# A change to a kernel

A Trainium2 kernel in Tile for eight cores. Each change is traced through the code before it is run; then its result is given, and at the end why.

## The inputs

From the reference program:

~~~python
kernel_name = 'mk_decoder_postln_d1_seqx_r8_faa8b7'
~~~

The reference program's inputs, by name, type and shape, before any split over the cores:

~~~text
x: bfloat16 [8, 256, 128]
ctx_1024: bfloat16 [8, 256, 128]
L0_attn_ln_w: bfloat16 [128]
L0_attn_ln_b: bfloat16 [128]
L0_attn_W_in: bfloat16 [128, 580]
L0_attn_dt_bias: bfloat16 [4]
L0_attn_A_log: bfloat16 [4]
L0_attn_D: bfloat16 [4]
L0_attn_rms_w: bfloat16 [256]
L0_attn_W_out: bfloat16 [256, 128]
L0_xattn_Wq: bfloat16 [128, 128]
L0_xattn_bq: bfloat16 [128]
L0_xattn_Wk: bfloat16 [128, 128]
L0_xattn_bk: bfloat16 [128]
L0_xattn_Wv: bfloat16 [128, 128]
L0_xattn_bv: bfloat16 [128]
L0_xattn_Wo: bfloat16 [128, 128]
L0_xattn_bo: bfloat16 [128]
L0_ffn_gate_kernel: bfloat16 [128, 8]
L0_ffn_w0: bfloat16 [8, 128, 512]
L0_ffn_w1: bfloat16 [8, 128, 512]
L0_ffn_wo: bfloat16 [8, 512, 128]
~~~

## The kernel

This version passes the check below. Lines that stand in the diff are not repeated here, as marked.

~~~python
import numpy as np
import ml_dtypes
from concourse import bass, mybir
F32 = mybir.dt.float32
BF16 = mybir.dt.bfloat16
AF = mybir.ActivationFunctionType
ALU = mybir.AluOpType
PSUM = bass.MemoryType.PSUM
def input_shard_spec():
    return {
# ... lines 11 to 17 stand in the diff
    c[:, C_ID:C_ID + 128] = np.eye(128)
    c[:, C_SL:C_SL + 128] = i[:, None] > i[None, :]
    c[:, C_U:C_U + 128] = i[:, None] <= i[None, :]
    t = np.arange(256, dtype=np.float32)
    inv = (1.0 / 10000.0 ** (np.arange(0, 16, 2, dtype=np.float32) / 16.0)).astype(np.float32)
    ang = t[None, :] * inv[:, None]
    cos = np.ones((32, 256), np.float32)
    sin = np.zeros((32, 256), np.float32)
    cos[0:16:2] = np.cos(ang)
    cos[1:16:2] = np.cos(ang)
    sin[0:16:2] = -np.sin(ang)
    sin[1:16:2] = np.sin(ang)
    c[:, C_TB:C_TB + 256] = 0.5 * np.concatenate([cos, sin, cos, sin], 0)
# ... lines 31 to 36 stand in the diff
    V, S, G, T, SP = nc.vector, nc.scalar, nc.gpsimd, nc.tensor, nc.sync
    out = outs[0]
    ctab = nc.inline_tensor(_consts(), name="ktab")
    with tc.sbuf_pool(name="sb", bufs=1) as sb:
        def st(shape, dt, name):
# ... lines 42 to 90 stand in the diff
            SP.dma_start(out=w1[:, e2, :], in_=ins["L0_ffn_w1"][e2].rearrange("e d f -> d e f"))
            SP.dma_start(out=wo[:, e2], in_=ins["L0_ffn_wo"][e2].rearrange("e (p c) d -> p e c d", p=128))
# ... lines 93 to 123 stand in the diff
            for t in range(2):
                V.tensor_scalar(out=xn[:, t, :], in0=x_sb[:, t, :], scalar1=mv1[:, t, 0:1], scalar2=rs1[:, t:t + 1],
# ... lines 126 to 135 stand in the diff
            for t in range(2):
# ... lines 137 to 147 stand in the diff
            for t in range(2):
                T.matmul(xp[:, t, :], lhsT=hT[:, t * 128:(t + 1) * 128], rhs=WX[:, 256:512], start=True, stop=True)
            zp = ps([128, 2, 256], F32, "zp")
# ... lines 151 to 170 stand in the diff
            PBC = st([128, 2, 256], BF16, "PBC")
            V.scalar_tensor_tensor(out=PBC[:], in0=tb[:], scalar=1.0, in1=bcp[:], op0=ALU.add, op1=ALU.mult)
            V.tensor_tensor(out=PBC[:], in0=PBC[:], in1=cst[:, C_TB:C_TB + 512].rearrange("p (a b) -> p a b", a=2), op=ALU.mult)
            gp = ps([128, 3, 128], F32, "gp")
            T.matmul(gp[:, 0, :], lhsT=PBC[:, 0, 0:128], rhs=PBC[:, 1, 0:128], start=True, stop=True)
            T.matmul(gp[:, 1, :], lhsT=PBC[:, 0, 128:256], rhs=PBC[:, 1, 128:256], start=True, stop=True)
# ... lines 177 to 200 stand in the diff
            S.activation(out=tz[:], in_=zp[:], func=AF.Tanh, scale=0.5)
            sz = st([128, 2, 256], BF16, "sz")
# ... lines 203 to 217 stand in the diff
                    dst = yp[64 * (h % 2):64 * (h % 2) + 64, h // 2, :]
                    hs = slice(h * 64, h * 64 + 64)
                    T.matmul(dst, lhsT=Px[:, lt, hs], rhs=idD[:, h, :], start=True, stop=False)
                    if lt == 0:
                        T.matmul(dst, lhsT=Xc[:, 0, hs], rhs=M[:, 0, h, :], start=False, stop=True)
                    else:
                        T.matmul(dst, lhsT=Xc[:, 1, hs], rhs=M[:, 1, h, :], start=False, stop=False)
                        T.matmul(dst, lhsT=Xc[:, 0, hs], rhs=M[:, 2, h, :], start=False, stop=True)
                V.tensor_tensor(out=yz[:, lt], in0=sz[:, :, lt * 128:(lt + 1) * 128], in1=yp[:], op=ALU.mult)
                V.tensor_tensor(out=sq[:, lt], in0=yz[:, lt], in1=yz[:, lt], op=ALU.mult)
                op_ = ps([128, 132], F32, f"op{lt}")
                for c in range(2):
# ... lines 230 to 388 stand in the diff
~~~

## The check

Each version is built for the chip and then run in the instruction-level simulator with its race detector on. The run must end, and the outputs must be finite and agree with the reference within bounds. A version can fail by a data race, a semaphore race, a deadlock, NaN or inf, wrong values, a read of memory that it has not written, or a refusal by the build. The simulator fills memory that was never written with NaN and refuses most reads of bytes that still belong to an earlier tile. Tile gives a tile its slot at its first write; tiles of one tag take their slots in the order in which the code first writes them, while other ready work may be reordered; a deadlock over slots is found when the kernel is built.

## Change 1, to the kernel above

~~~diff
--- before.py
+++ after.py
@@ -11,7 +11,7 @@
         "x": (("core_a", "core_b", "hbm"), None, None),
         "ctx_1024": (("core_a", "core_b", "hbm"), None, None),
     }
-C_ID, C_SL, C_U, C_TB, C_TC, C_HM, C_END = 0, 128, 256, 384, 640, 896, 900
+C_ID, C_SL, C_U, C_TB, C_TC, C_HM, C_HB, C_END = 0, 128, 256, 384, 640, 896, 900, 916
 def _consts():
     c = np.zeros((128, C_END), np.float32)
     i = np.arange(128)
@@ -31,6 +31,7 @@
     c[:, C_TC:C_TC + 256] = 0.5 * np.concatenate([cos, cos, sin, sin], 0)
     for j in range(4):
         c[:, C_HM + j] = ((i // 8) % 4) == j
+    c[:, C_HB:C_HB + 16] = (i[:, None] // 8) == np.arange(16)[None, :]
     return c.astype(ml_dtypes.bfloat16)
 def kernel(tc, ins, outs):
     nc = tc.nc
@@ -42,49 +43,48 @@
             return sb.tile(shape, dt, name=name)
         x_sb = st([128, 2, 128], BF16, "x_sb")
         cst = st([128, C_END], BF16, "cst")
-        WX = st([128, 644], BF16, "WX")
+        WX = st([128, 580], BF16, "WX")
         lnw = st([128, 1], BF16, "lnw")
         lnb = st([128, 1], BF16, "lnb")
         dtb = st([1, 4], BF16, "dtb")
         alog = st([128, 4], BF16, "alog")
         dsk = st([128, 4], BF16, "dsk")
         ctx = st([128, 2, 128], BF16, "ctx")
-        wkr = st([128, 128], BF16, "wkr")
-        wqr = st([128, 128], BF16, "wqr")
-        wvr = st([128, 128], BF16, "wvr")
-        wor = st([128, 128], BF16, "wor")
+        wr = st([128, 4, 128], BF16, "wr")
         bq = st([128, 1], BF16, "bq")
         bk = st([128, 1], BF16, "bk")
         bv = st([1, 128], BF16, "bv")
         bo = st([1, 128], BF16, "bo")
+        boc = st([128, 1], BF16, "boc")
         rmsw = st([128, 2], BF16, "rmsw")
         wout = st([128, 2, 128], BF16, "wout")
         gate = st([128, 8], BF16, "gate")
         w0 = st([128, 8, 512], BF16, "w0")
         w1 = st([128, 8, 512], BF16, "w1")
         wo = st([128, 8, 4, 128], BF16, "wo")
-        def col(v, n=128):
+        def col(v):
             return v[:].rearrange("(p a) -> p a", a=1)
+        def row(v):
+            return v[:].rearrange("(a p) -> a p", a=1)
         SP.dma_start(out=x_sb[:], in_=ins["x"][0].rearrange("(t p) d -> p t d", p=128))
-        S.dma_start(out=cst[:], in_=ctab[:, :])
-        SP.dma_start(out=WX[:, 0:580], in_=ins["L0_attn_W_in"][:, :])
-        G.dma_start(out=lnw[:], in_=col(ins["L0_attn_ln_w"]))
-        G.dma_start(out=lnb[:], in_=col(ins["L0_attn_ln_b"]))
+        S.dma_start(out=WX[:], in_=ins["L0_attn_W_in"][:, :])
+        SP.dma_start(out=cst[:], in_=ctab[:, :])
         S.dma_start(out=alog[:], in_=ins["L0_attn_A_log"][:].partition_broadcast(128))
-        G.dma_start(out=dtb[:], in_=ins["L0_attn_dt_bias"][:].rearrange("(a p) -> a p", a=1))
-        G.dma_start(out=dsk[:], in_=ins["L0_attn_D"][:].partition_broadcast(128))
+        SP.dma_start(out=lnw[:], in_=col(ins["L0_attn_ln_w"]))
+        S.dma_start(out=lnb[:], in_=col(ins["L0_attn_ln_b"]))
+        SP.dma_start(out=dtb[:], in_=row(ins["L0_attn_dt_bias"]))
+        SP.dma_start(out=dsk[:], in_=ins["L0_attn_D"][:].partition_broadcast(128))
         SP.dma_start(out=ctx[:], in_=ins["ctx_1024"][0].rearrange("(t p) d -> p t d", p=128))
-        SP.dma_start(out=wkr[:], in_=ins["L0_xattn_Wk"][:, :])
-        SP.dma_start(out=wvr[:], in_=ins["L0_xattn_Wv"][:, :])
-        SP.dma_start(out=wqr[:], in_=ins["L0_xattn_Wq"][:, :])
+        for i, nm in enumerate(("Wk", "Wv", "Wq", "Wo")):
+            SP.dma_start(out=wr[:, i, :], in_=ins["L0_xattn_" + nm][:, :])
         SP.dma_start(out=wout[:], in_=ins["L0_attn_W_out"][:, :].rearrange("(c p) d -> p c d", p=128))
-        G.dma_start(out=rmsw[:], in_=ins["L0_attn_rms_w"][:].rearrange("(c p) -> p c", p=128))
-        G.dma_start(out=bk[:], in_=col(ins["L0_xattn_bk"]))
-        G.dma_start(out=bq[:], in_=col(ins["L0_xattn_bq"]))
-        G.dma_start(out=bv[:], in_=ins["L0_xattn_bv"][:].rearrange("(a p) -> a p", a=1))
-        G.dma_start(out=bo[:], in_=ins["L0_xattn_bo"][:].rearrange("(a p) -> a p", a=1))
-        SP.dma_start(out=wor[:], in_=ins["L0_xattn_Wo"][:, :])
+        SP.dma_start(out=rmsw[:], in_=ins["L0_attn_rms_w"][:].rearrange("(c p) -> p c", p=128))
+        SP.dma_start(out=bk[:], in_=col(ins["L0_xattn_bk"]))
+        SP.dma_start(out=bv[:], in_=row(ins["L0_xattn_bv"]))
+        SP.dma_start(out=bq[:], in_=col(ins["L0_xattn_bq"]))
         SP.dma_start(out=gate[:], in_=ins["L0_ffn_gate_kernel"][:, :])
+        SP.dma_start(out=bo[:], in_=row(ins["L0_xattn_bo"]))
+        SP.dma_start(out=boc[:], in_=col(ins["L0_xattn_bo"]))
         for q in range(4):
             e2 = slice(2 * q, 2 * q + 2)
             SP.dma_start(out=w0[:, e2, :], in_=ins["L0_ffn_w0"][e2].rearrange("e d f -> d e f"))
@@ -93,31 +93,59 @@
         ident = cst[:, C_ID:C_ID + 128]
         SLm = cst[:, C_SL:C_SL + 128]
         Um = cst[:, C_U:C_U + 128]
-        TBt = cst[:, C_TB:C_TB + 256]
-        TCt = cst[:, C_TC:C_TC + 256]
-        ones = st([128, 128], BF16, "ones")
-        V.memset(ones[:], 1.0)
         nhalf = st([128, 2], F32, "nhalf")
         V.memset(nhalf[:], -0.5)
         ebase = st([128, 4], F32, "ebase")
         V.memset(ebase[:], float(np.float32(np.e)))
+        ones = st([128, 128], BF16, "ones")
+        V.memset(ones[:], 1.0)
+        mean1 = st([128, 128], BF16, "mean1")
+        V.memset(mean1[:], 1.0 / 128)
+        warm = st([128, 1], F32, "warm")
+        S.activation(out=warm[:], in_=nhalf[:, 0:1], func=AF.Softplus)
+        Vx = st([128, 2, 4, 4, 32], BF16, "Vx")
+        Ox = st([128, 4, 32], BF16, "Ox")
+        G.memset(Vx[:], 0.0)
+        G.memset(Ox[:], 0.0)
+        for j in range(4):
+            G.memset(Ox[:, j, 8 * j:8 * j + 8], 1.0)
         def rsqrt2(dst, src):
             G.tensor_tensor(out=dst, in0=src, in1=nhalf[:, 0:dst.shape[1]], op=ALU.pow)
-        def ln_stats(src_of_t, eps, nm):
-            bst = st([128, 2, 6], F32, nm + "_st")
-            mv = st([128, 2, 2], F32, nm + "_mv")
-            ve = st([128, 2], F32, nm + "_ve")
-            rs = st([128, 2], F32, nm + "_rs")
-            for t in range(2):
-                V.bn_stats(out=bst[:, t, :], in_=src_of_t(t))
-                V.bn_aggr(out=mv[:, t, :], in_=bst[:, t, :])
-            V.tensor_scalar(out=ve[:], in0=mv[:, :, 1], scalar1=eps, scalar2=None, op0=ALU.add)
-            rsqrt2(rs[:], ve[:])
+        def rsqrt_eps(dst, src, eps):
+            V.tensor_scalar(out=dst, in0=src, scalar1=eps, scalar2=None, op0=ALU.add)
+            rsqrt2(dst, dst)
+        def ln1(src, eps, nm):
+            bst = st([128, 6], F32, nm + "_st")
+            mv = st([128, 2], F32, nm + "_mv")
+            rs = st([128, 1], F32, nm + "_rs")
+            V.bn_stats(out=bst[:], in_=src)
+            V.bn_aggr(out=mv[:], in_=bst[:])
+            rsqrt_eps(rs[:], mv[:, 1:2], eps)
             return mv, rs
+        def norm(dst, src, mv, rs):
+            V.tensor_scalar(out=dst, in0=src, scalar1=mv[:, 0:1], scalar2=rs[:], op0=ALU.subtract, op1=ALU.mult)
         with tc.psum_pool(name="pa", bufs=8) as pa:
             def ps(shape, dt=F32, name="p"):
                 return pa.tile(shape, dt, tag="p", name=name)
-            mv1, rs1 = ln_stats(lambda t: x_sb[:, t, :], 1e-6, "l1")
+            bst = st([128, 2, 6], F32, "l1_st")
+            mv1 = st([128, 2, 2], F32, "l1_mv")
+            rs1 = st([128, 2], F32, "l1_rs")
+            for t in range(2):
+                V.bn_stats(out=bst[:, t, :], in_=x_sb[:, t, :])
+                V.bn_aggr(out=mv1[:, t, :], in_=bst[:, t, :])
+            rsqrt_eps(rs1[:], mv1[:, :, 1], 1e-6)
+            b_lhs = st([128, 2, 128], BF16, "b_lhs")
+            for i in range(2):
+                wsl = WX[:, 512 + 32 * i:544 + 32 * i]
+                pr = wsl.rearrange("p (a b) -> p a b", b=2)
+                if i == 0:
+                    dst = b_lhs[:, 0, :].rearrange("p (r s k) -> p s r k", r=2, s=2)
+                else:
+                    dst = b_lhs[:, 1, :].rearrange("p (s r k) -> p s r k", r=2, s=2)
+                V.tensor_copy(out=dst[:, 0], in_=wsl.unsqueeze(1).to_broadcast([128, 2, 32]))
+                dsw = dst[:, 1].rearrange("p r (a b) -> p r a b", b=2)
+                for b in range(2):
+                    V.tensor_copy(out=dsw[:, :, :, b], in_=pr[:, :, 1 - b].unsqueeze(1).to_broadcast([128, 2, 16]))
             xn = st([128, 2, 128], BF16, "xn")
             hT = st([128, 256], BF16, "hT")
             hTp = ps([128, 256], BF16, "hTp")
@@ -126,10 +154,6 @@
                                 op0=ALU.subtract, op1=ALU.mult)
                 T.transpose(hTp[:, t * 128:(t + 1) * 128], xn[:, t, :], ident)
             V.tensor_scalar(out=hT[:], in0=hTp[:], scalar1=lnw[:], scalar2=lnb[:], op0=ALU.mult, op1=ALU.add)
-            pr = WX[:, 512:576].rearrange("p (a b) -> p a b", b=2)
-            sw = WX[:, 580:644].rearrange("p (a b) -> p a b", b=2)
-            G.tensor_copy(out=sw[:, :, 0], in_=pr[:, :, 1])
-            G.tensor_copy(out=sw[:, :, 1], in_=pr[:, :, 0])
             aneg = st([128, 4], F32, "aneg")
             G.tensor_tensor(out=aneg[:], in0=ebase[:], in1=alog[:], op=ALU.pow)
             dtp = ps([128, 2, 4], F32, "dtp")
@@ -137,11 +161,6 @@
                 T.matmul(dtp[:, t, :], lhsT=hT[:, t * 128:(t + 1) * 128], rhs=WX[:, 576:580], start=True, stop=False)
                 T.matmul(dtp[:, t, :], lhsT=ones[0:1, :], rhs=dtb[:], start=False, stop=True)
             bcp = ps([128, 2, 256], F32, "bcp")
-            quad = WX[:, 512:644]
-            b_lhs = st([128, 2, 128], BF16, "b_lhs")
-            for r in range(4):
-                G.tensor_copy(out=b_lhs[:, 0, r * 32:(r + 1) * 32], in_=WX[:, 512 + 68 * (r % 2):544 + 68 * (r % 2)])
-                G.tensor_copy(out=b_lhs[:, 1, r * 32:(r + 1) * 32], in_=WX[:, 544 + 68 * (r // 2):576 + 68 * (r // 2)])
             for i in range(2):
                 T.matmul(bcp[:, i, :], lhsT=b_lhs[:, i, :], rhs=hT[:], start=True, stop=True)
             xp = ps([128, 2, 256], F32, "xp")
@@ -151,20 +170,20 @@
             for c in range(2):
                 T.matmul(zp[:, c, :], lhsT=WX[:, c * 128:(c + 1) * 128], rhs=hT[:], start=True, stop=True)
             dt = st([128, 2, 4], F32, "dt")
-            S.activation(out=dt[:], in_=dtp[:], func=AF.Softplus)
-            a = st([128, 2, 4], F32, "a")
-            V.scalar_tensor_tensor(out=a[:], in0=dt[:], scalar=-1.0, in1=aneg[:].unsqueeze(1).to_broadcast([128, 2, 4]),
+            dti = S.activation(out=dt[:], in_=dtp[:], func=AF.Softplus)
+            ab = st([128, 2, 4], BF16, "ab")
+            V.scalar_tensor_tensor(out=ab[:], in0=dt[:], scalar=-1.0, in1=aneg[:].unsqueeze(1).to_broadcast([128, 2, 4]),
                                    op0=ALU.mult, op1=ALU.mult)
-            ab = st([128, 4], BF16, "ab")
-            V.tensor_copy(out=ab[:], in_=a[:, 0, :])
+            dth = st([128, 2, 4], F32, "dth")
+            V.tensor_scalar(out=dth[:], in0=dt[:], scalar1=0.5, scalar2=None, op0=ALU.mult)
             AU = st([128, 2, 4, 128], BF16, "AU")
             for t in range(2):
-                for h in range(4):
-                    V.tensor_scalar(out=AU[:, t, h, :], in0=Um, scalar1=a[:, t, h:h + 1], scalar2=None, op0=ALU.mult)
+                V.tensor_tensor(out=AU[:, t], in0=Um.unsqueeze(1).to_broadcast([128, 4, 128]),
+                                in1=ab[:, t, :].unsqueeze(2).to_broadcast([128, 4, 128]), op=ALU.mult)
             sg = [ps([128, 4, 128], F32, f"sg{i}") for i in range(3)]
             T.matmul(sg[0][:], lhsT=SLm, rhs=AU[:, 0], start=True, stop=True)
             T.matmul(sg[1][:], lhsT=SLm, rhs=AU[:, 1], start=True, stop=True)
-            T.matmul(sg[2][:], lhsT=SLm, rhs=ab[:].unsqueeze(2).to_broadcast([128, 4, 128]), start=True, stop=False)
+            T.matmul(sg[2][:], lhsT=SLm, rhs=ab[:, 0, :].unsqueeze(2).to_broadcast([128, 4, 128]), start=True, stop=False)
             T.matmul(sg[2][:], lhsT=ones[:], rhs=AU[:, 1], start=False, stop=True)
             tb = st([128, 2, 256], BF16, "tb")
             S.activation(out=tb[:], in_=bcp[:], func=AF.Tanh, scale=0.5)
@@ -177,24 +196,25 @@
             T.matmul(gp[:, 2, :], lhsT=PBC[:, 0, 0:128], rhs=PBC[:, 1, 128:256], start=True, stop=True)
             gs = st([128, 3, 128], BF16, "gs")
             V.tensor_tensor(out=gs[:, 0:2, :], in0=gp[:, 0:2, :], in1=Um.unsqueeze(1).to_broadcast([128, 2, 128]), op=ALU.mult)
-            V.tensor_copy(out=gs[:, 2, :], in_=gp[:, 2, :])
+            S.copy(out=gs[:, 2, :], in_=gp[:, 2, :])
             tx = st([128, 2, 256], BF16, "tx")
+            Px = st([128, 2, 256], BF16, "Px")
+            Xc = st([128, 2, 256], BF16, "Xc")
+            L = st([128, 3, 4, 128], BF16, "L")
+            M = st([128, 3, 4, 128], BF16, "M")
+            S.activation(out=L[:, 0], in_=sg[0][:], func=AF.Exp)
             S.activation(out=tx[:], in_=xp[:], func=AF.Tanh, scale=0.5)
-            Px = st([128, 2, 256], BF16, "Px")
+            V.tensor_tensor(out=M[:, 0], in0=L[:, 0], in1=gs[:, 0, :].unsqueeze(1).to_broadcast([128, 4, 128]), op=ALU.mult)
             V.scalar_tensor_tensor(out=Px[:], in0=tx[:], scalar=1.0, in1=xp[:], op0=ALU.add, op1=ALU.mult)
-            dth = st([128, 2, 4], F32, "dth")
-            V.tensor_scalar(out=dth[:], in0=dt[:], scalar1=0.5, scalar2=None, op0=ALU.mult)
-            Xc = st([128, 2, 256], BF16, "Xc")
-            V.tensor_tensor(out=Xc[:].rearrange("p t (h d) -> p (t h) d", h=4), in0=Px[:].rearrange("p t (h d) -> p (t h) d", h=4),
-                            in1=dth[:].rearrange("p t h -> p (t h)").unsqueeze(2).to_broadcast([128, 8, 64]), op=ALU.mult)
+            for t in range(2):
+                V.tensor_tensor(out=Xc[:, t].rearrange("p (h d) -> p h d", h=4), in0=Px[:, t].rearrange("p (h d) -> p h d", h=4),
+                                in1=dth[:, t, :].unsqueeze(2).to_broadcast([128, 4, 64]), op=ALU.mult)
             idD = st([128, 4, 128], BF16, "idD")
             dskf = st([128, 4], F32, "dskf")
             G.tensor_scalar(out=dskf[:], in0=dsk[:], scalar1=0.5, scalar2=None, op0=ALU.mult)
             for h in range(4):
-                G.tensor_scalar(out=idD[:, h, :], in0=ident, scalar1=dskf[:, h:h + 1], scalar2=None, op0=ALU.mult)
-            L = st([128, 3, 4, 128], BF16, "L")
-            M = st([128, 3, 4, 128], BF16, "M")
-            for i in range(3):
+                S.activation(out=idD[:, h, :], in_=ident, func=AF.Copy, scale=dskf[:, h:h + 1])
+            for i in (1, 2):
                 S.activation(out=L[:, i], in_=sg[i][:], func=AF.Exp)
                 V.tensor_tensor(out=M[:, i], in0=L[:, i], in1=gs[:, i, :].unsqueeze(1).to_broadcast([128, 4, 128]), op=ALU.mult)
             tz = st([128, 2, 256], BF16, "tz")
@@ -203,15 +223,18 @@
             V.scalar_tensor_tensor(out=sz[:], in0=tz[:], scalar=1.0, in1=zp[:], op0=ALU.add, op1=ALU.mult)
             woutw = st([128, 2, 128], BF16, "woutw")
             for c in range(2):
-                G.tensor_scalar(out=woutw[:, c, :], in0=wout[:, c, :], scalar1=rmsw[:, c:c + 1], scalar2=None, op0=ALU.mult)
+                G.tensor_scalar(out=woutw[:, c, :], in0=wout[:, c, :], scalar1=rmsw[:, c:c + 1], scalar2=16.0,
+                                op0=ALU.mult, op1=ALU.mult)
+            x2x = st([128, 2, 128], F32, "x2x")
+            S.activation(out=x2x[:], in_=x_sb[:], func=AF.Copy, scale=2.0)
             yz = st([128, 2, 2, 128], BF16, "yz")
             sq = st([128, 2, 2, 128], BF16, "sq")
             y1 = st([128, 2, 128], F32, "y1")
-            msq = st([128, 2], F32, "msq")
-            rr = st([128, 2], F32, "rr")
-            x2x = st([128, 2, 128], F32, "x2x")
-            G.tensor_scalar(out=x2x[:], in0=x_sb[:], scalar1=2.0, scalar2=None, op0=ALU.mult)
-            opss = []
+            x1b = st([128, 2, 128], BF16, "x1b")
+            x1T = st([128, 256], BF16, "x1T")
+            QT = st([128, 256], BF16, "QT")
+            wT = st([128, 4, 128], BF16, "wT")
+            mv2, rs2 = [None, None], [None, None]
             for lt in range(2):
                 yp = ps([128, 2, 128], F32, f"yp{lt}")
                 for h in range(4):
@@ -230,159 +253,171 @@
                     T.matmul(op_[:, 128:129], lhsT=sq[:, lt, c, :], rhs=ones[:, 0:1], start=(c == 0), stop=(c == 1))
                 for c in range(2):
                     T.matmul(op_[:, 0:128], lhsT=yz[:, lt, c, :], rhs=woutw[:, c, :], start=(c == 0), stop=(c == 1))
-                V.tensor_scalar(out=msq[:, lt:lt + 1], in0=op_[:, 128:129], scalar1=1.0 / 256, scalar2=4e-6, op0=ALU.mult, op1=ALU.add)
-                rsqrt2(rr[:, lt:lt + 1], msq[:, lt:lt + 1])
-                V.scalar_tensor_tensor(out=y1[:, lt, :], in0=op_[:, 0:128], scalar=rr[:, lt:lt + 1], in1=x2x[:, lt, :],
+                msq = st([128, 1], F32, f"msq{lt}")
+                rr = st([128, 1], F32, f"rr{lt}")
+                V.tensor_scalar(out=msq[:], in0=op_[:, 128:129], scalar1=4e-6 * 256, scalar2=None, op0=ALU.add)
+                rsqrt2(rr[:], msq[:])
+                V.scalar_tensor_tensor(out=y1[:, lt, :], in0=op_[:, 0:128], scalar=rr[:], in1=x2x[:, lt, :],
                                        op0=ALU.mult, op1=ALU.add)
-            mv2, rs2 = ln_stats(lambda t: y1[:, t, :], 1e-5, "l2")
-            x1b = st([128, 2, 128], BF16, "x1b")
-            x1f = st([128, 2, 128], F32, "x1f")
-            x1T = st([128, 256], BF16, "x1T")
-            x1Tp = ps([128, 256], BF16, "x1Tp")
-            for t in range(2):
-                V.tensor_scalar(out=x1b[:, t, :], in0=y1[:, t, :], scalar1=mv2[:, t, 0:1], scalar2=rs2[:, t:t + 1],
-                                op0=ALU.subtract, op1=ALU.mult)
-                T.transpose(x1Tp[:, t * 128:(t + 1) * 128], x1b[:, t, :], ident)
-            V.tensor_copy(out=x1T[:], in_=x1Tp[:])
-            for t in range(2):
-                G.tensor_scalar(out=x1f[:, t, :], in0=y1[:, t, :], scalar1=mv2[:, t, 0:1], scalar2=rs2[:, t:t + 1],
-                                op0=ALU.subtract, op1=ALU.mult)
-            wT = {}
-            for nm, src in (("k", wkr), ("v", wvr), ("q", wqr), ("o", wor)):
-                p = ps([128, 128], BF16, "wTp" + nm)
-                T.transpose(p[:], src[:], ident)
-                wT[nm] = st([128, 128], BF16, "wT" + nm)
-                V.tensor_copy(out=wT[nm][:], in_=p[:])
+                mv2[lt], rs2[lt] = ln1(y1[:, lt, :], 1e-5, f"l2{lt}")
+                norm(x1b[:, lt, :], y1[:, lt, :], mv2[lt], rs2[lt])
+                x1Tp = ps([128, 128], BF16, f"x1Tp{lt}")
+                tsl = slice(lt * 128, lt * 128 + 128)
+                T.transpose(x1Tp[:], x1b[:, lt, :], ident)
+                V.tensor_copy(out=x1T[:, tsl], in_=x1Tp[:])
+                qp = ps([128, 128], F32, f"qp{lt}")
+                T.matmul(qp[:], lhsT=wT[:, 2, :], rhs=x1T[:, tsl], start=True, stop=True)
+                V.tensor_scalar(out=QT[:, tsl], in0=qp[:], scalar1=bq[:], scalar2=None, op0=ALU.add)
+            wTp = ps([128, 4, 128], BF16, "wTp")
+            for i in range(4):
+                T.transpose(wTp[:, i, :], wr[:, i, :], ident)
+            S.copy(out=wT[:], in_=wTp[:])
             cTp = ps([128, 256], BF16, "cTp")
             cT = st([128, 256], BF16, "cT")
             for t in range(2):
                 T.transpose(cTp[:, t * 128:(t + 1) * 128], ctx[:, t, :], ident)
-            V.tensor_copy(out=cT[:], in_=cTp[:])
+            S.copy(out=cT[:], in_=cTp[:])
             kp = ps([128, 256], F32, "kp")
-            T.matmul(kp[:], lhsT=wT["k"][:], rhs=cT[:], start=True, stop=True)
-            kb = st([128, 256], BF16, "kb")
-            V.tensor_scalar(out=kb[:], in0=kp[:], scalar1=bk[:], scalar2=None, op0=ALU.add)
+            T.matmul(kp[:], lhsT=wT[:, 0, :], rhs=cT[:], start=True, stop=True)
+            hmf = st([128, 4], F32, "hmf")
+            G.tensor_copy(out=hmf[:], in_=cst[:, C_HM:C_HM + 4])
+            bkm = st([128, 4], F32, "bkm")
+            G.tensor_scalar(out=bkm[:], in0=hmf[:], scalar1=bk[:], scalar2=None, op0=ALU.mult)
             Kx = st([128, 4, 256], BF16, "Kx")
             for j in range(4):
-                V.tensor_scalar(out=Kx[:, j, :], in0=kb[:], scalar1=cst[:, C_HM + j:C_HM + j + 1], scalar2=None, op0=ALU.mult)
+                S.activation(out=Kx[:, j, :], in_=kp[:], func=AF.Identity, scale=hmf[:, j:j + 1], bias=bkm[:, j:j + 1])
             vp = ps([128, 2, 128], F32, "vp")
             for t in range(2):
-                T.matmul(vp[:, t, :], lhsT=cT[:, t * 128:(t + 1) * 128], rhs=wT["v"][:], start=True, stop=False)
+                T.matmul(vp[:, t, :], lhsT=cT[:, t * 128:(t + 1) * 128], rhs=wT[:, 1, :], start=True, stop=False)
                 T.matmul(vp[:, t, :], lhsT=ones[0:1, :], rhs=bv[:], start=False, stop=True)
-            Vx = st([128, 2, 4, 4, 32], BF16, "Vx")
-            Ox = st([128, 4, 32], BF16, "Ox")
-            G.memset(Vx[:], 0.0)
-            G.memset(Ox[:], 0.0)
+            vs = st([128, 2, 128], BF16, "vs")
+            S.copy(out=vs[:], in_=vp[:])
             for j in range(4):
-                G.memset(Ox[:, j, 8 * j:8 * j + 8], 1.0)
                 for t in range(2):
-                    V.tensor_copy(out=Vx[:, t, :, j, 8 * j:8 * j + 8],
-                                  in_=vp[:, t, :].rearrange("p (g j d) -> p g j d", g=4, j=4)[:, :, j, :])
-            qp = ps([128, 256], F32, "qp")
-            T.matmul(qp[:], lhsT=wT["q"][:], rhs=x1T[:], start=True, stop=True)
-            QT = st([128, 256], BF16, "QT")
-            V.tensor_scalar(out=QT[:], in0=qp[:], scalar1=bq[:], scalar2=None, op0=ALU.add)
-        OT = st([128, 256], BF16, "OT")
+                    G.tensor_copy(out=Vx[:, t, :, j, 8 * j:8 * j + 8],
+                                  in_=vs[:, t, :].rearrange("p (g j d) -> p g j d", g=4, j=4)[:, :, j, :])
+            identf = st([128, 128], F32, "identf")
+            G.tensor_copy(out=identf[:], in_=ident)
+            gmp = ps([128, 32], F32, "gmp")
+            T.matmul(gmp[:, 0:8], lhsT=mean1[:], rhs=gate[:], start=True, stop=True)
+            Gc = st([128, 8], F32, "Gc")
+            V.tensor_tensor(out=Gc[:], in0=gate[:], in1=gmp[:, 0:8], op=ALU.subtract)
+            Gcb = st([128, 8], BF16, "Gcb")
+            V.tensor_copy(out=Gcb[:], in_=Gc[:])
+            T.matmul(gmp[:, 8:16], lhsT=wr[:, 3, :], rhs=Gcb[:], start=True, stop=True)
+            WG = st([128, 8], BF16, "WG")
+            V.tensor_copy(out=WG[:], in_=gmp[:, 8:16])
+            lgx = st([128, 2, 8], F32, "lgx")
+            y1T = st([128, 2, 128], F32, "y1T")
+            for t in range(2):
+                y1Tp = ps([128, 128], F32, f"y1Tp{t}")
+                T.transpose(y1Tp[:], y1[:, t, :], identf[:])
+                V.tensor_copy(out=y1T[:, t, :], in_=y1Tp[:])
+                lgp = ps([128, 8], F32, f"lgp{t}")
+                T.matmul(lgp[:], lhsT=y1T[:, t, :], rhs=Gc[:], start=True, stop=True)
+                V.tensor_scalar(out=lgx[:, t, :], in0=lgp[:], scalar1=rs2[t][:], scalar2=None, op0=ALU.mult)
+        OT = st([128, 2, 128], BF16, "OT")
         isq8 = float(1.0 / np.sqrt(np.float32(8.0)))
         with tc.psum_pool(name="pb", bufs=1, reuse_waits="tile") as pb, tc.sbuf_pool(name="ptp", bufs=4) as ptp:
-            num = pb.tile([128, 256], F32, name="num")
-            den = pb.tile([128, 256], F32, name="den")
-            for j in range(4):
-                for gg in range(2):
-                    sp_ = pb.tile([128, 2, 2, 256], F32, tag="s", bufs=3, name="sp")
-                    for gi in range(2):
-                        g = 2 * gg + gi
-                        for kt in range(2):
-                            T.matmul(sp_[:, gi, kt, :], lhsT=Kx[32 * g:32 * g + 32, j, kt * 128:(kt + 1) * 128],
-                                     rhs=QT[32 * g:32 * g + 32, :], start=True, stop=True)
-                    pt = ptp.tile([128, 2, 2, 256], BF16, tag="pt", name="pt")
-                    S.activation(out=pt[:], in_=sp_[:], func=AF.Exp, scale=isq8)
-                    for kt in range(2):
-                        for gi in range(2):
-                            g = 2 * gg + gi
-                            fl = dict(start=(j == 0 and kt == 0), stop=(j == 3 and kt == 1))
-                            T.matmul(num[32 * g:32 * g + 32, :], lhsT=Vx[:, kt, g, j, :], rhs=pt[:, gi, kt, :],
-                                     tile_position=(0, 32 * g), **fl)
-                            T.matmul(den[32 * g:32 * g + 32, :], lhsT=Ox[:, j, :], rhs=pt[:, gi, kt, :],
-                                     tile_position=(0, 32 * g), **fl)
-            rden = st([128, 256], F32, "rden")
-            V.reciprocal(out=rden[:], in_=den[:])
-            V.tensor_tensor(out=OT[:], in0=rden[:], in1=num[:], op=ALU.mult)
-        with tc.psum_pool(name="pc", bufs=8, reuse_waits="tile") as pc, tc.sbuf_pool(name="mw", bufs=4) as mw:
-            def ps(shape, dt=F32, name="p"):
-                return pc.tile(shape, dt, tag="p", name=name)
-            y2 = st([128, 2, 128], F32, "y2")
-            ap_ = ps([128, 2, 128], F32, "ap")
-            for t in range(2):
-                T.matmul(ap_[:, t, :], lhsT=OT[:, t * 128:(t + 1) * 128], rhs=wT["o"][:], start=True, stop=False)
-                T.matmul(ap_[:, t, :], lhsT=ones[0:1, :], rhs=bo[:], start=False, stop=True)
-                V.tensor_tensor(out=y2[:, t, :], in0=x1f[:, t, :], in1=ap_[:, t, :], op=ALU.add)
-            mv3, rs3 = ln_stats(lambda t: y2[:, t, :], 1e-5, "l3")
-            x2f = st([128, 2, 128], F32, "x2f")
-            xhl = st([128, 2, 2, 128], BF16, "xhl")
-            xT = st([128, 2, 256], BF16, "xT")
-            xTp = ps([128, 2, 256], BF16, "xTp")
-            for t in range(2):
-                V.tensor_scalar(out=x2f[:, t, :], in0=y2[:, t, :], scalar1=mv3[:, t, 0:1], scalar2=rs3[:, t:t + 1],
-                                op0=ALU.subtract, op1=ALU.mult)
-                V.tensor_copy(out=xhl[:, 0, t, :], in_=x2f[:, t, :])
-                V.tensor_tensor(out=xhl[:, 1, t, :], in0=x2f[:, t, :], in1=xhl[:, 0, t, :], op=ALU.subtract)
-                for i in range(2):
-                    T.transpose(xTp[:, i, t * 128:(t + 1) * 128], xhl[:, i, t, :], ident)
-            V.tensor_copy(out=xT[:], in_=xTp[:])
-            lg = ps([128, 2, 8], F32, "lg")
-            lgs = st([128, 2, 8], F32, "lgs")
-            for t in range(2):
-                for i in range(2):
-                    T.matmul(lg[:, t, :], lhsT=xT[:, i, t * 128:(t + 1) * 128], rhs=gate[:], start=(i == 0), stop=(i == 1))
-            V.tensor_copy(out=lgs[:], in_=lg[:])
-            m8 = st([128, 2, 8], F32, "m8")
-            nb = st([128, 2], F32, "nb")
-            tg = st([128, 2, 8], F32, "tg")
-            mk = st([128, 2, 8], F32, "mk")
-            cb = st([128, 2, 8], BF16, "cb")
-            for t in range(2):
-                V.max(out=m8[:, t, :], in_=lgs[:, t, :])
-                V.tensor_scalar(out=nb[:, t:t + 1], in0=m8[:, t, 0:1], scalar1=m8[:, t, 1:2], scalar2=-0.5, op0=ALU.add, op1=ALU.mult)
-                S.activation(out=tg[:, t, :], in_=lgs[:, t, :], func=AF.Tanh, bias=nb[:, t:t + 1])
-                V.tensor_scalar(out=mk[:, t, :], in0=lgs[:, t, :], scalar1=m8[:, t, 1:2], scalar2=0.5, op0=ALU.is_ge, op1=ALU.mult)
-                V.scalar_tensor_tensor(out=cb[:, t, :], in0=tg[:, t, :], scalar=1.0, in1=mk[:, t, :], op0=ALU.add, op1=ALU.mult)
-            op = ps([128, 2, 128], F32, "moe")
-            T.matmul(op[:], lhsT=ident, rhs=xhl[:, 0], start=True, stop=False)
-            T.matmul(op[:], lhsT=ident, rhs=xhl[:, 1], start=False, stop=False)
-            for e in range(8):
-                cbp = ps([128, 256], F32, "cbp")
-                for t in range(2):
-                    T.matmul(cbp[:, t * 128:(t + 1) * 128], lhsT=cb[:, t, e:e + 1].to_broadcast([128, 128]), rhs=ident,
-                             start=True, stop=True)
-                xe = mw.tile([128, 256], BF16, tag="xe", name="xe")
-                V.tensor_tensor(out=xe[:], in0=xT[:, 0, :], in1=cbp[:], op=ALU.mult)
+            num = pb.tile([128, 2, 128], F32, name="num")
+            den = pb.tile([128, 2, 128], F32, name="den")
+            for t in range(2):
+                tsl = slice(t * 128, t * 128 + 128)
+                for jj in range(2):
+                    for gg in range(2):
+                        sp_ = pb.tile([128, 2, 2, 2, 128], F32, tag="s", bufs=2, name="sp")
+                        for ji in range(2):
+                            for kt in range(2):
+                                for gi in range(2):
+                                    g, j = 2 * gg + gi, 2 * jj + ji
+                                    T.matmul(sp_[:, gi, ji, kt, :], lhsT=Kx[32 * g:32 * g + 32, j, kt * 128:(kt + 1) * 128],
+                                             rhs=QT[32 * g:32 * g + 32, tsl], start=True, stop=True)
+                        pt = ptp.tile([128, 2, 2, 2, 128], BF16, tag="pt", name="pt")
+                        S.activation(out=pt[:], in_=sp_[:], func=AF.Exp, scale=isq8)
+                        for ji in range(2):
+                            for kt in range(2):
+                                for gi in range(2):
+                                    g, j = 2 * gg + gi, 2 * jj + ji
+                                    fl = dict(start=(j == 0 and kt == 0), stop=(j == 3 and kt == 1))
+                                    T.matmul(num[32 * g:32 * g + 32, t, :], lhsT=Vx[:, kt, g, j, :], rhs=pt[:, gi, ji, kt, :],
+                                             tile_position=(0, 32 * g), **fl)
+                                    T.matmul(den[32 * g:32 * g + 32, t, :], lhsT=Ox[:, j, :], rhs=pt[:, gi, ji, kt, :],
+                                             tile_position=(0, 32 * g), **fl)
+                rden = ptp.tile([128, 128], F32, tag="rden", name="rden")
+                V.reciprocal(out=rden[:], in_=den[:, t, :])
+                V.tensor_tensor(out=OT[:, t, :], in0=rden[:], in1=num[:, t, :], op=ALU.mult)
+        res = st([128, 2, 128], BF16, "res")
+        with tc.psum_pool(name="pc", bufs=1, reuse_waits="tile") as pc, tc.sbuf_pool(name="mw", bufs=4) as mw:
+            ops_ = [pc.tile([128, 128], F32, name=f"moe{t}") for t in range(2)]
+            def pg(shape, dt=F32, name="g"):
+                return pc.tile(shape, dt, tag="g", bufs=2, name=name)
+            xT = st([128, 2, 128], BF16, "xT")
+            xe = st([128, 2, 8, 128], BF16, "xe")
+            def route(t):
+                ap_ = pg([128, 136], F32, "ap")
+                T.matmul(ap_[:, 0:128], lhsT=ident, rhs=x1b[:, t, :], start=True, stop=False)
+                T.matmul(ap_[:, 0:128], lhsT=ones[0:1, :], rhs=bo[:], start=False, stop=False)
+                T.matmul(ap_[:, 0:128], lhsT=OT[:, t, :], rhs=wT[:, 3, :], start=False, stop=True)
+                T.matmul(ap_[:, 128:136], lhsT=boc[:].to_broadcast([128, 128]), rhs=Gcb[:], start=True, stop=False)
+                T.matmul(ap_[:, 128:136], lhsT=OT[:, t, :], rhs=WG[:], start=False, stop=True)
+                mv3, rs3 = ln1(ap_[:, 0:128], 1e-5, f"l3{t}")
+                lgs = st([128, 8], F32, f"lgs{t}")
+                V.tensor_tensor(out=lgs[:], in0=lgx[:, t, :], in1=ap_[:, 128:136], op=ALU.add)
+                m8 = st([128, 8], F32, f"m8{t}")
+                V.max(out=m8[:], in_=lgs[:])
+                nb = st([128, 1], F32, f"nb{t}")
+                V.tensor_scalar(out=nb[:], in0=m8[:, 0:1], scalar1=m8[:, 1:2], scalar2=0.5, op0=ALU.add, op1=ALU.mult)
+                mk = st([128, 8], F32, f"mk{t}")
+                V.tensor_scalar(out=mk[:], in0=lgs[:], scalar1=m8[:, 1:2], scalar2=0.5, op0=ALU.is_ge, op1=ALU.mult)
+                x2b = st([128, 128], BF16, f"x2b{t}")
+                norm(x2b[:], ap_[:, 0:128], mv3, rs3)
+                d8 = st([128, 8], F32, f"d8{t}")
+                V.tensor_scalar(out=d8[:], in0=lgs[:], scalar1=nb[:], scalar2=rs3[:], op0=ALU.subtract, op1=ALU.mult)
+                xTp = pg([128, 128], BF16, "xTp")
+                T.transpose(xTp[:], x2b[:], ident)
+                V.tensor_copy(out=xT[:, t, :], in_=xTp[:])
+                tg = st([128, 8], F32, f"tg{t}")
+                S.activation(out=tg[:], in_=d8[:], func=AF.Tanh)
+                cb = st([128, 8], BF16, f"cb{t}")
+                V.scalar_tensor_tensor(out=cb[:], in0=tg[:], scalar=1.0, in1=mk[:], op0=ALU.add, op1=ALU.mult)
                 for hf in range(2):
-                    h1 = ps([128, 2, 256], F32, "h1")
-                    h2 = ps([128, 2, 256], F32, "h2")
-                    for ci in range(2):
-                        c = hf * 2 + ci
-                        T.matmul(h1[:, ci, :], lhsT=w0[:, e, c::4], rhs=xT[:, 0, :], start=True, stop=True)
-                    for ci in range(2):
-                        c = hf * 2 + ci
-                        T.matmul(h2[:, ci, :], lhsT=w1[:, e, c::4], rhs=xe[:], start=True, stop=True)
-                    sl = mw.tile([128, 2, 256], BF16, tag="sl", name="sl")
+                    cbp = pg([128, 4, 128], F32, "cbp")
+                    for e in range(4):
+                        T.matmul(cbp[:, e, :], lhsT=cb[:, 4 * hf + e:4 * hf + e + 1].to_broadcast([128, 128]), rhs=ident,
+                                 start=True, stop=True)
+                    V.tensor_tensor(out=xe[:, t, 4 * hf:4 * hf + 4, :], in0=xT[:, t, :].unsqueeze(1).to_broadcast([128, 4, 128]),
+                                    in1=cbp[:], op=ALU.mult)
+                T.matmul(ops_[t][:], lhsT=ident, rhs=x2b[:], start=True, stop=False)
+            def experts(t):
+                for e in range(8):
+                    h1 = pc.tile([128, 4, 128], F32, tag="h", bufs=4, name="h1")
+                    h2 = pc.tile([128, 4, 128], F32, tag="h", bufs=4, name="h2")
+                    for c in range(4):
+                        T.matmul(h1[:, c, :], lhsT=w0[:, e, c::4], rhs=xT[:, t, :], start=True, stop=True)
+                    for c in range(4):
+                        T.matmul(h2[:, c, :], lhsT=w1[:, e, c::4], rhs=xe[:, t, e, :], start=True, stop=True)
+                    sl = mw.tile([128, 4, 128], BF16, tag="sl", name="sl")
                     S.activation(out=sl[:], in_=h1[:], func=AF.Silu)
-                    it = mw.tile([128, 2, 256], BF16, tag="it", name="it")
+                    it = mw.tile([128, 4, 128], BF16, tag="it", name="it")
                     V.tensor_tensor(out=it[:], in0=sl[:], in1=h2[:], op=ALU.mult)
-                    for ci in range(2):
-                        c = hf * 2 + ci
-                        for t in range(2):
-                            T.matmul(op[:, t, :], lhsT=it[:, ci, t * 128:(t + 1) * 128], rhs=wo[:, e, c, :],
-                                     start=False, stop=(e == 7 and c == 3 and t == 1))
-            mv4, rs4 = ln_stats(lambda t: op[:, t, :], 1e-5, "l4")
-            res = st([128, 2, 128], BF16, "res")
-            for t in range(2):
-                V.tensor_scalar(out=res[:, t, :], in0=op[:, t, :], scalar1=mv4[:, t, 0:1], scalar2=rs4[:, t:t + 1],
-                                op0=ALU.subtract, op1=ALU.mult)
-            every = st([128, 8, 2, 128], BF16, "every")
-            with tc.collective(replica_groups=[list(range(8))], shared_outs=[every[:]], sems=1) as cc:
-                (recv,) = cc.sems
-                inc = cc.remote_dma_broadcast_einops(every[:], res[:], remote_sem=recv, repeat="R p t d -> S p R t d")
-                cc.wait_inc(recv, inc, acquire=[every[:]])
-            nc.sync.dma_start(out=out[:, :, :].rearrange("r (t p) d -> p r t d", p=128), in_=every[:])
+                    for c in range(4):
+                        T.matmul(ops_[t][:], lhsT=it[:, c, :], rhs=wo[:, e, c, :], start=False, stop=(e == 7 and c == 3))
+            def final(t):
+                mv4, rs4 = ln1(ops_[t][:], 1e-5, f"l4{t}")
+                norm(res[:, t, :], ops_[t][:], mv4, rs4)
+            route(0)
+            experts(0)
+            route(1)
+            experts(1)
+            final(0)
+            final(1)
+        every = [st([128, 8, 128], BF16, f"every{t}") for t in range(2)]
+        with tc.collective(replica_groups=[list(range(8))], shared_outs=[every[0][:], every[1][:]], sems=2) as cc:
+            incs = []
+            for t in range(2):
+                incs.append(cc.remote_dma_broadcast_einops(every[t][:], res[:, t, :], remote_sem=cc.sems[t],
+                                                           repeat="R p d -> S p R d"))
+            for t in range(2):
+                cc.wait_inc(cc.sems[t], incs[t], acquire=[every[t][:]])
+        for t in range(2):
+            nc.sync.dma_start(out=out[:, t * 128:(t + 1) * 128, :].rearrange("r p d -> p r d"), in_=every[t][:])
~~~

### Trace

1. The diff, hunk by hunk:
- Constants: `C_HB` added, `C_END` 916. `_consts` fills columns 900–915.
- Loads: `WX` shrinks to 580 columns. `wkr/wqr/wvr/wor` become `wr[128,4,128]`. `boc` is added, and G loads move to SP and S.
- Prologue: `nhalf`, `ones`, `mean1`, `warm`, zeroed `Vx`/`Ox`, and helpers `rsqrt_eps`, `ln1`, `norm`.
- `b_lhs` is built by V from `WX`. The `sw`/`quad` copies go.
- `ab` becomes `[128,2,4]`; `AU` uses broadcasts. `L`, `M`, `Px`, `Xc`, `idD` are reordered.
- `woutw` gains 16.0. `x1b`, `x1T`, `QT`, `wT`, `mv2`, `rs2` are declared before the `lt` loop.
- The `lt` loop gains `ln1`, `norm`, a transpose, `qp` and the `QT` write. After it come `wTp`, `cT`, `Kx`, `Vx` and gate logits.
- Attention splits by `t`; pool `pb` tag "s" has bufs 2. Pool `pc` has `moe0/1`, "g" and "h". MoE runs per `t`, with two broadcasts at the end on two semaphores.

2. Constants and `WX`. 900 + 16 = 916, and the table is `(128, C_END)`, so the slice fits. The highest `WX` column read is 579 (`WX[:, 576:580]`), and the load fills all 580. No reader of 580–643 remains, since the `G.tensor_copy` calls into `b_lhs` are removed.

3. `b_lhs`, by hand. For i=0, `wsl` is 512:544 and `dst` is `p s r k`, sizes 2, 2, 32. `dst[:, 0]` takes the plain copy twice, and `dst[:, 1]` takes the pair-swapped one through b=0 and b=1. In columns that is plain, swapped, plain, swapped, matching the removed `r % 2`. For i=1 the layout `(s r k)` gives plain, plain, swapped, swapped, matching `r // 2`. All 256 columns are written.

4. rms scale. Formerly the mean was sum/256 + 4e-6, raised to -0.5. Now it is (sum + 4e-6·256)^-0.5, smaller by a factor of 16. `woutw` multiplies by 16.0, so the product is unchanged.

5. `lt` loop, new names. Who writes each before its first read? For lt=0: `y1[:, 0]` is written by `scalar_tensor_tensor`; `ln1` reads it and writes `mv2[0]`, `rs2[0]`; `norm` writes `x1b[:, 0]`; the transpose writes `x1Tp0`; `V.tensor_copy(out=x1T[:, tsl], in_=x1Tp[:])` writes columns 0–127. Then comes
`T.matmul(qp[:], lhsT=wT[:, 2, :], rhs=x1T[:, tsl], start=True, stop=True)`.
Its `rhs` is written. Its `lhsT` is `wT`, declared just above by `wT = st([128, 4, 128], BF16, "wT")`, which writes nothing.

6. Is there a writer of `wT` above this matmul? The old code held a dict `wT = {}`, filled after the old loop, and the old `qp` matmul stood after that fill. Now the only writer printed is `S.copy(out=wT[:], in_=wTp[:])`. It follows `for i in range(4): T.transpose(wTp[:, i, :], wr[:, i, :], ident)`, at the indentation of `for lt in range(2):`, below that loop's last line `V.tensor_scalar(out=QT[:, tsl], ...)`. So both trips, lt=0 and lt=1, name `wT[:, 2, :]` before any write is traced. The portions between the diff's hunks are printed in the kernel, so no hidden line fills it.

7. Could the scheduler move the copy ahead of the matmul? Dependencies follow the order in which accesses are traced. The matmul is traced first, so the copy is a later write over bytes an earlier instruction reads: a write-after-read edge, which makes the copy wait for the matmul. Reordering of other ready work cannot reverse that edge. Also, the tile gets its slot at its first write, which is that same copy, so at the read the tile holds no bytes at all. The access is a read of a tile never written, whichever stage reports it; had it run, the operand would be the NaN fill.

8. Remaining places. PSUM in `pb`: one `sp` is 8·128·4 = 4096 bytes, two banks; two buffers make four, and `num` and `den` make six of eight. In `pc`: two `moe`, two "g", four "h" make eight. Both fit.

9. Accumulation groups in shared banks. In `ap_`, the group on 0:128 stops before the group on 128:136 starts. The second start clears the bank's bits but not data, as the Trainium skill's PSUM page states, so the finished sum stays. In `num`, the t=0 group of a quadrant ends at j=3, kt=1 before the t=1 start in that quadrant: same reasoning.

10. Operand legality. `G.tensor_copy` into `Vx` reads `vs`, an SBUF copy of `vp`, so GpSimd touches no PSUM. `Gc` takes one PSUM input, `gmp`, beside SBUF `gate`. `y1T` and `Gc` are both F32, and `y1Tp` is F32 with `identf`. `lgx` uses `rs2[t]`, set in the loop. `Vx` and `Ox` are zeroed before their partial writes.

11. Routing algebra. `nb` is half the sum of the top two logits; (l − nb)·rs3 feeds the Tanh. The old bias was −0.5 of the sum on scaled logits, so the argument agrees once the logits are centred by `Gc` and multiplied by `rs3`. The order of the top two is unaffected by the positive `rs3`.

12. Tail. Each half of `res` is written by `final(t)` before its broadcast; each broadcast has its own `cc.sems[t]` and wait. No shared count.

13. Weighing. Only steps 5–7 leave a fault, and it holds on every schedule: the query projection reads `wT` before its sole writer. The forecast is a failure for reading memory never written, met at the lt=0 `qp` matmul, ahead of any NaN in an output.

Verdict before the run: it reads memory that it has not written, or goes out of bounds (chance of passing: 3 in 100).

### Result

The version read memory that it had not written, or went out of bounds.

~~~text
concourse.bass_interp.WorkerFailure: Worker process crashed during simulation: 1 (exit code 1), 2 (exit code 1), 3 (exit code 1), 4 (exit code 1), 5 (exit code 1), 6 (exit code 1), 7 (exit code 1), 8 (exit code 1)
Worker 1 raised RuntimeError: Attempt to read data for sbuf tensor wT_277 (id: 65) accessed memory that's uninitialized
(The other workers' errors are in this exception's `raised`, and on stderr.)
~~~

## Trying a fix

Steps 5–7 found this fault: the message's sbuf tensor `wT_277` is the tile `wT`, read as `wT[:, 2, :]` by the lt=0 `qp` matmul ahead of `S.copy(out=wT[:], in_=wTp[:])`. The transposes and that copy must be traced before the `lt` loop.

~~~diff
--- before.py
+++ after.py
@@ -235,4 +235,8 @@
             QT = st([128, 256], BF16, "QT")
             wT = st([128, 4, 128], BF16, "wT")
+            wTp = ps([128, 4, 128], BF16, "wTp")
+            for i in range(4):
+                T.transpose(wTp[:, i, :], wr[:, i, :], ident)
+            S.copy(out=wT[:], in_=wTp[:])
             mv2, rs2 = [None, None], [None, None]
             for lt in range(2):
@@ -269,8 +273,4 @@
                 T.matmul(qp[:], lhsT=wT[:, 2, :], rhs=x1T[:, tsl], start=True, stop=True)
                 V.tensor_scalar(out=QT[:, tsl], in0=qp[:], scalar1=bq[:], scalar2=None, op0=ALU.add)
-            wTp = ps([128, 4, 128], BF16, "wTp")
-            for i in range(4):
-                T.transpose(wTp[:, i, :], wr[:, i, :], ident)
-            S.copy(out=wT[:], in_=wTp[:])
             cTp = ps([128, 256], BF16, "cTp")
             cT = st([128, 256], BF16, "cT")
~~~

All four blocks of `wT` are written before either `qp` matmul is traced, and `wr` and `ident` are loaded earlier. `wTp` takes 1024 bytes, one bank of tag "p"; it may wait for an older tile whose readers are already traced, so no slot cycle follows. The remaining risk is a fault hidden so far in the new attention, routing or broadcasts, such as rounding of `Gcb` and `WG` changing a top-two choice; the hand checks found none. Chance of passing: 85 in 100.

The patched version passed the check.

The run confirms that the version passes once the weight transposes and their copy stand before the `lt` loop; it was not run on a chip. The patch cures the fault: both `qp` matmuls now depend on written weights. It keeps every part of the change and gives up only the old place of four lines. The other place to mend is the `qp` matmul with its `QT` write, moved below the copy, at the cost of their place in each trip.

## Why change 1 failed

Program order decides: Tile orders accesses as the code traces them, so a write traced after a read can only be ordered behind it, and declaring a tile writes nothing.

In the passing kernel the `qp` matmul came after the `wT` dict was filled; that order protected it.

A chip would be harmed too: by the code, the query projection for both values of `lt` would multiply by whatever SBUF held (not run).

The trace in hindsight. The forecast was right, and steps 5 to 7 decided it. The message settles step 7's doubt about "whichever stage reports it": the simulator did, after a build.

Step 7's "at the read the tile holds no bytes at all" is not borne out: the message gives an SBUF tensor with an id whose accessed memory was uninitialized, and the simulator refused that read.

The bank counts in step 8 hold: 8·128·4 = 4096 bytes, two banks; 2·2 + 2 = 6; 2 + 2 + 4 = 8. Step 4's factor of 16 and step 2's 916 recount correctly. The first fault hid no second one that the check finds, since the patched version passed. No step rested on left-out lines.

To carry over. When a change moves a consumer to an earlier place, find the traced write of each operand it reads, and check that it is traced before the first such read, above the loop or earlier in the same trip; a declaration of the tile is not a write.
